# A change to a kernel

A Trainium2 kernel in Tile. Each change is traced through the code before it is run; then its result is given, and at the end why.

## The inputs

From the reference program:

~~~python
kernel_name = 'mk_adj_resnorm_d2_adj_512_bfedf4'
def setup_inputs(seed: int = 0):
    np.random.seed(seed)
    _w = jnp.asarray
    def _rec_inputs():
        import jax
        import jax.numpy as jnp
        _gk = jax.random.key(seed)
        x = -0.0003929 + 0.9999 * jax.random.normal(jax.random.fold_in(_gk, 1), (64, 256, 512), jnp.float32)
        _a = jax.random.bernoulli(jax.random.fold_in(_gk, 2), 0.125, (64, 256, 256))
        _a = jnp.logical_or(_a, jnp.swapaxes(_a, -1, -2))
        _a = jnp.logical_or(_a, jnp.eye(256, dtype=bool))
        _af = _a.astype(jnp.float32)
        _af = _af * jax.random.uniform(jax.random.fold_in(_gk, 3), (64, 256, 256), jnp.float32, 0.05, 1)
        adj = _af
        _nm = jnp.ones((64, 256), dtype=bool)
        nodemask = jnp.where(_nm, 1.0, 0.0).astype(jnp.float32)
        return x, adj, nodemask
    x, adj, nodemask = _rec_inputs()
    def _L0_gnn_setup():
        import jax, jax.numpy as jnp
        import numpy as np
        EPS = 1e-06
        key = jax.random.key(seed)
        k1, k2, k3 = jax.random.split(key, 3)
        B, N, F, O = (8, 4096, 512, 512)
        x = jax.random.normal(k1, (B, N, F), dtype=jnp.float32)
        adj = jax.random.uniform(k2, (B, N, N), dtype=jnp.float32)
        W = jax.random.normal(k3, (O, 2 * F), dtype=jnp.float32) * (1.0 / np.sqrt(2 * F))
        return {'x': x, 'adj': adj, 'W': W}
    _L0_gnn_all = _L0_gnn_setup()
    _L0_gnn_in = {k: v for k, v in _L0_gnn_all.items() if k in ('W', )}
    del _L0_gnn_all
    def _L1_gnn_setup():
        import jax, jax.numpy as jnp
        import numpy as np
        B, N, IN_DIM, ATT_DIM = (2, 8192, 512, 512)
        key = jax.random.key(seed)
        k1, k2, k3, k4 = jax.random.split(key, 4)
        X = jax.random.normal(k1, (B, N, IN_DIM), dtype=jnp.float32)
        adj = jax.random.uniform(k2, (B, N, N), dtype=jnp.float32)
        mask = jnp.ones((B, N), dtype=jnp.float32)
        Wqk = jax.random.normal(k3, (IN_DIM, 2 * ATT_DIM), dtype=jnp.float32) / np.sqrt(IN_DIM)
        Wv = jax.random.normal(k4, (IN_DIM, IN_DIM), dtype=jnp.float32) / np.sqrt(IN_DIM)
        return {'X': X, 'adj': adj, 'mask': mask, 'Wqk': Wqk, 'Wv': Wv}
    _L1_gnn_all = _L1_gnn_setup()
    _L1_gnn_in = {k: v for k, v in _L1_gnn_all.items() if k in ('Wqk', 'Wv', )}
    del _L1_gnn_all
    return {
        "x": x,
        "adj": adj,
        "nodemask": nodemask,
        "L0_gnn_W": _L0_gnn_in["W"],
        "L1_gnn_Wqk": _L1_gnn_in["Wqk"],
        "L1_gnn_Wv": _L1_gnn_in["Wv"],
    }
~~~

## The kernel

This version passes the check below. Lines that stand in the diff are not repeated here, as marked.

~~~python
# ... lines 1 to 5 stand in the diff
from concourse._compat import with_exitstack
from concourse.masks import make_identity
F32 = mybir.dt.float32
BF16 = mybir.dt.bfloat16
AF = mybir.ActivationFunctionType
OP = mybir.AluOpType
AX = mybir.AxisListType
P = 128
Q = 32
DEG_EPS = 1e-6
LN_EPS = 1e-5
A11, A21, A12, A22 = ((u, v) for u in range(2) for v in range(2))
S1, S2, S3, S4 = range(4)
class Side:
    def __init__(self, pool, name):
        self.pool, self.name = pool, name
        self.a = pool.tile([P, 2, 2, 2, 2, P], F32, name=name)
        self.s = self.i = None
    def open_sums(self):
        self.s = self.pool.tile([P, 2, 4, 2, P], F32, name=self.name + "_s")
        self.i = self.pool.tile([P, 4, 3, P], F32, name=self.name + "_i")
    def block(self, s, ks):
        return self.s[:, ks, s] if isinstance(s, int) else self.a[:, ks, s[0], :, s[1]]
    def chunk(self, s, k, e):
# ... lines 30 to 35 stand in the diff
    tc: tile.TileContext,
    x: bass.AP,
    x_t: bass.AP,
    adj: bass.AP,
    adj_t: bass.AP,
    mask_t: bass.AP,
    w_t: bass.AP,
    wqk_t: bass.AP,
    wv: bass.AP,
    out: bass.AP,
):
    nc = tc.nc
    B, N, F = x.shape
    A = wqk_t.shape[0] // 2
    NT, NF, NA = N // P, F // P, A // P
    H, HF = NF // 2, F // 2
    NP = B // 2
    assert NT == 2 and NF == 4 and B % 2 == 0
    inv_scale = 1.0 / float(A) ** 0.5
    nc.scalar.preload_act_table_set("natural_log_exp_and_others")
    const = ctx.enter_context(tc.tile_pool(name="const", bufs=1))
    pool = ctx.enter_context(tc.tile_pool(name="pool", bufs=1))
    small = ctx.enter_context(tc.tile_pool(name="small", bufs=4))
    psum = ctx.enter_context(tc.tile_pool(name="psum", bufs=1, space=bass.MemoryType.PSUM))
    dram = ctx.enter_context(tc.tile_pool(name="dram", bufs=2, space=bass.MemoryType.DRAM))
# ... lines 61 to 87 stand in the diff
    def load_adj(j):
        adjs[j] = pool.tile([P, 2, NT, N], F32, name="adj", bufs=2)
        for k in range(2):
            first(adjs[j][:, k], adj_t[2 * j + k].rearrange("(t p) i -> p t i", p=P))
    def load_rows(j):
        rows[j] = pool.tile([P, 2 * NT * F], F32, name="turn")[:, :2 * NT * N].rearrange(
            "p (k t n) -> p k t n", k=2, t=NT)
        for k in range(2):
            first(rows[j][:, k], adj[2 * j + k].rearrange("(t p) j -> p t j", p=P))
    def load_x(j):
        xs[j] = pool.tile([P, 2, NT, F], F32, name="x")
        for k in range(2):
            first(xs[j][:, k], x[2 * j + k].rearrange("(t p) f -> p t f", p=P))
    def load_xT(j):
        Xs[j] = Side(pool, "xT")
        for k in range(2):
            first(Xs[j].a[:, k].rearrange("p h e t n -> p (h e) (t n)"),
                   x_t[2 * j + k].rearrange("(c p) n -> p c n", p=P))
    w0 = const.tile([P, 2 * NF, F], F32, name="w0")
    w1 = const.tile([P, 2 * NF, F], F32, name="w1")
    setup = ExitStack()
    sp = setup.enter_context(tc.tile_pool(name="setup", bufs=1))
    wqk = sp.tile([P, 2 * NA, F], F32, name="wqk")
    for a in range(NA):
        src = wqk_t.rearrange("(h a p) f -> a p h f", p=P, h=2)[a]
        first(wqk.rearrange("p (h a) f -> a p h f", h=2)[a], src)
    w0_of = w_t.rearrange("(k h p) o -> k p h o", p=P, h=H)
    for k in (0, 2):
        first(w0[:, k * H:(k + 1) * H, :], w0_of[k])
    load_xT(0)
    for k in (3, 1):
        first(w0[:, k * H:(k + 1) * H, :], w0_of[k])
    load_adj(0)
    load_rows(0)
    load_x(0)
    mask_sb = const.tile([P, B, NT], F32, name="mask_sb")
    first(mask_sb, mask_t)
    first(w1[:, NF:, :], wv.rearrange("(c p) o -> p c o", p=P))
# ... lines 126 to 137 stand in the diff
               ones[:, None, :].to_broadcast([1, F // P, P]), start=True)
    for pair in banks:
        fill(pair)
    def weight_product(c, ps):
        def unit(a):
# ... lines 143 to 169 stand in the diff
        return sides
    def outer_sums(X, eng, ks=slice(0, 2)):
# ... lines 172 to 210 stand in the diff
        s = lambda r: X.i[:, r, n]
        lo, hi = w[:, :HF], w[:, HF:]
        fifth = []
# ... lines 214 to 263 stand in the diff
        def twice(ps, s, b, start=True):
            for k in range(2):
                mm(ps[:, k * HF:(k + 1) * HF], a[s][:, k], w[b][:, k], start=start and k == 0)
        def of(ps):
# ... lines 268 to 357 stand in the diff
        row = rows_w[j] = small.tile([P, P // Q, 2 * NT * Q], F32, name="row", bufs=1)
        d = rows_d.pop(j).rearrange("(a c) q -> a c q", c=Q)[:, :2 * NT, :]
# ... lines 360 to 437 stand in the diff
    def layer1(j, q, o, u, y):
# ... lines 439 to 479 stand in the diff
    pu, py, pf, pw = banks
    open1 = None
    late = None
    for j in range(NP):
# ... lines 484 to 490 stand in the diff
            load_adj(j)
            sumsA[j] = adj_sums(j)
        u, y, o = pf, py, pu
        ys[j] = pool.tile([P, 2, NT, F], F32, name="y")
        a1, a2, a3, a4, a5, a6, a7 = layer0(j, o, u, y)
        i = inner("P1", X, W0, pw[0], u, a1)
        k = inner("P5", X, W0, pw[1], y, a5)
        m = inner("P2", X, W0, pw[0], o, a2)
        p, q = pairs(u, X, S2, W0["T2"], a6), pairs(u, X, S3, W0["T3"], a7)
        r, s = pairs(y, X, S4, W0["B22"], a3), pairs(u, X, A22, W0["T4"], a4)
        if j == 0:
            f = weight_product(2, pu[0]) + weight_product(3, pu[1])
# ... lines 503 to 511 stand in the diff
            fetch_scores(j - 2)
# ... lines 513 to 543 stand in the diff
            k = inner("P2", Y, W1, y[0], o2, b2)
            run("s s j a b s j c d s j e k j g k f", s=s, j=jj, k=k, **g)
        if j + 1 < NP:
# ... lines 547 to 575 stand in the diff
    send_scores(j - 1)
    fetch_scores(j - 1)
    flush()
    sumsM[j] = adj_sums(j)
# ... lines 580 to 589 stand in the diff
    aggs[j] = late.tile([P, 2, NT, F], F32, name="agg")
    q = pool.tile([P, 2, NT, F], F32, name="y")[:, :, 0]
    b1, b2, b3, b4, b5, b6, b7, b8 = layer1(j, q, o, u, y)
    g = gather(sumsM.pop(j), T, aggs[j], pw[0], o[1], o[0])
    run("i a i b i c i d e f g", i=inner("P1", X, W1, pw[1], u, b1), **g)
    flush()
    vs[j] = [late.tile([P, NT, F], F32, name="v", bufs=2) for _ in range(2)]
    h, q = pairs(u, X, S2, W1["T2"], b6), pairs(u, X, S3, W1["T3"], b7)
    run("m h i h m h i h m q i q m q q i", m=inner("P2", X, W1, pw[1], o, b2), h=h, q=q,
        i=inner("P5", X, W1, pw[0], y, b5))
    b8()
    run("h h h h", h=pairs(u, X, A22, W1["T4"], b4))
    w = small.tile([P, 2, NT], F32, name="w", bufs=1)
    scale_scores(j, w)
    run("h h h h", h=pairs(y, X, S4, W1["B22"], b3))
    probs[j] = small.tile([P, 2, NT], F32, name="probs", bufs=2)
    for k in range(2):
        softmax_last(j, k, w, (pw, pu)[k])
    finish(j)
    flush()
def kernel(x, adj, nodemask, L0_gnn_W, L1_gnn_Wqk, L1_gnn_Wv):
    import numpy as np
    import concourse.bacc as bacc
    from concourse.bass_utils import run_bass_kernel_spmd
    B, N, F = x.shape
    nc = bacc.Bacc("TRN2", target_bir_lowering=False, num_devices=1, dynamic_dma_scratch_size=1024)
    given = {
        "x": np.ascontiguousarray(x),
        "x_t": np.ascontiguousarray(np.transpose(x, (0, 2, 1))),
        "adj": np.ascontiguousarray(adj),
        "adj_t": np.ascontiguousarray(np.transpose(adj, (0, 2, 1))),
        "mask_t": np.ascontiguousarray(np.transpose(np.reshape(nodemask, (B, N // P, P)), (2, 0, 1))),
        "w_t": np.ascontiguousarray(np.transpose(L0_gnn_W)),
        "wqk_t": np.ascontiguousarray(np.transpose(L1_gnn_Wqk)),
        "wv": np.ascontiguousarray(L1_gnn_Wv),
    }
    args = [nc.dram_tensor(n, a.shape, mybir.dt.from_np(a.dtype), kind="ExternalInput").ap()
            for n, a in given.items()]
    args.append(nc.dram_tensor("out", (B, N, F), F32, kind="ExternalOutput").ap())
    with tile.TileContext(nc) as tc:
        resnorm_kernel(tc, *args)
    r = run_bass_kernel_spmd(nc, [given], core_ids=[0])
    return r.results[0]["out"]
~~~

## The check

Each version is built for the chip and then run in the instruction-level simulator with its race detector on. The run must end, and the outputs must be finite and agree with the reference within bounds. A version can fail by a data race, a semaphore race, a deadlock, NaN or inf, wrong values, a read of memory that it has not written, or a refusal by the build. The simulator fills memory that was never written with NaN and refuses most reads of bytes that still belong to an earlier tile. Tile gives a tile its slot at its first write; tiles of one tag take their slots in the order in which the code first writes them, while other ready work may be reordered; a deadlock over slots is found when the kernel is built. The race detector takes semaphore waits and drains, with what follows from them, as order. Queue order serves between TensorE's matmuls and transposes, except in the row-tile case below; on another engine it does not order a compute instruction's write after an earlier compute instruction's read, whatever the distance. It also counts as data races, when nothing orders them, two engines on one PSUM bank and 32-partition quadrant, reads included; two matmuls from different row tiles of one tiling mode into one bank and quadrant; and two Pool instructions in which different Q7 cores both read or both write the same 16 partitions, the cores being counted from each operand's start partition. A wait on an engine's compute instruction covers its earlier compute instructions. Most reads of SBUF or PSUM bytes last written under another tensor's name are refused, padding included.

## Change 1, to the kernel above

~~~diff
--- before.py
+++ after.py
@@ -1,5 +1,5 @@
 from collections import deque
-from contextlib import ExitStack, nullcontext
+from contextlib import ExitStack
 import concourse.bass as bass
 import concourse.tile as tile
 from concourse import mybir
@@ -30,6 +30,17 @@
         return self.s[:, k, s, e] if isinstance(s, int) else self.a[:, k, s[0], e, s[1]]
     def first_row(self, k, e):
         return self.a[:, k, :, e, 0]
+class InOrder:
+    def __init__(self, tc, engine, clock, cost):
+        self.tc, self.engine, self.clock, self.cost, self.free = tc, engine, clock, cost, 0.0
+    def __getattr__(self, name):
+        def do(out, *args, **kwargs):
+            size = 1
+            for n in out.shape[1:]:
+                size *= n
+            self.free = max(self.free, self.clock[0]) + self.cost(name, size)
+            return self.tc.keep_in_program_order(getattr(self.engine, name)(out, *args, **kwargs))
+        return do
 @with_exitstack
 def resnorm_kernel(
     ctx: ExitStack,
@@ -61,27 +72,41 @@
     banks = [[psum.tile([P, F], F32, name=f"bank{2 * n + k}") for k in range(2)] for n in range(4)]
     (adjs, rows, xs, Xs, rdegs, sumsA, sumsM, owns, ys, zs, aggs, vs, x1Ts, scores, columns, rows_d, rows_w,
      probs) = ({} for _ in range(18))
-    late_work, spare = deque(), [0.0]
-    def tick(us):
-        spare[0] = min(spare[0] + us, 1.5)
-        while late_work and spare[0] > 0.0:
-            cost, work = late_work.popleft()
-            spare[0] -= cost
-            work()
-    def flush():
-        while late_work:
-            late_work.popleft()[1]()
-    def soon(us=0.7):
-        spare[0] -= us
+    clock, chains = [0.0], []
+    vec = InOrder(tc, nc.vector, clock, lambda name, n: 0.07 + n / 960)
+    act = InOrder(tc, nc.scalar, clock,
+                  lambda name, n: 0.07 + n / 1200 if name == "copy" else 0.2 + n / 1000)
+    gp = InOrder(tc, nc.gpsimd, clock, lambda name, n: 0.0)
+    room = {vec: 0.4, act: 0.3}
+    def queue(rank, name, *steps):
+        chains.append((rank, name, [clock[0]], deque(steps)))
+        chains.sort(key=lambda c: c[0])
+    def step(chain):
+        _, _, ready, steps = chain
+        eng, work = steps.popleft()
+        work()
+        ready[0] = eng.free + 0.3 if steps and steps[0][0] is not eng else 0.0
+        if not steps:
+            chains.remove(chain)
+    def tick():
+        while True:
+            for c in list(chains):
+                if c[2][0] <= clock[0] and c[3][0][0].free <= clock[0] + room[c[3][0][0]]:
+                    step(c)
+                    break
+            else:
+                return
+    def flush(*names):
+        for c in list(chains):
+            while c in chains and (not names or c[1] in names):
+                step(c)
     def run(order, **units):
         for name in order.split():
             units[name].pop(0)()
-    vector, places, tops = [None], [None], [None, None]
-    def behind(ins):
-        return tc.issue_after(ins) if ins else nullcontext()
+    places = [None]
     def mm(ps, a, b, start=False):
-        i = nc.tensor.matmul(ps, a, b, start=start, stop=True, skip_group_check=True)
-        tc.keep_in_program_order(i)
+        tc.keep_in_program_order(nc.tensor.matmul(ps, a, b, start=start, stop=True, skip_group_check=True))
+        clock[0] += 0.43 if tuple(ps.shape[1:]) == (F,) else 0.215
     def first(out, in_):
         return tc.keep_in_program_order(nc.sync.dma_start(out, in_))
     send = first
@@ -126,12 +151,12 @@
     ident = const.tile([P, P], F32, name="ident")
     make_identity(nc, ident)
     eps = const.tile([P, 1], F32, name="eps")
-    nc.vector.memset(eps, LN_EPS)
+    vec.memset(eps, LN_EPS)
     wide = [const.tile([P, Q], F32, name=f"wide{k}") for k in (0, 1)]
     for w in wide:
-        nc.vector.memset(w, 0.0)
+        vec.memset(w, 0.0)
     ones = const.tile([1, P], BF16, name="ones")
-    nc.vector.memset(ones, 1.0)
+    vec.memset(ones, 1.0)
     def fill(pair):
         for k in range(2):
             mm(pair[k].rearrange("p (a n) -> p a n", n=P), ones,
@@ -143,27 +168,28 @@
             def go():
                 mm(ps, wqk[:, a, c * P:(c + 1) * P], wqk[:, NA + a, :], start=(a == 0))
                 if a == NA - 1:
-                    nc.scalar.copy(w1[:, c, :], ps)
-                tick(0.85)
+                    act.copy(w1[:, c, :], ps)
+                tick()
             return go
         return [unit(a) for a in range(NA)]
-    def weight_sums(w, name):
+    def weight_sums(w, name, do):
         b11, b21, b12, b22 = (w[:, k * H:(k + 1) * H, :] for k in range(4))
         t1, t2, t4 = (const.tile([P, H, F], F32, name=f"{name}{k}") for k in (1, 2, 4))
         it = const.tile([P, 3, 3, HF], F32, name=f"{name}i")
         sides = {"B22": b22, "T2": t2, "T3": b12, "T4": t4}
-        nc.vector.tensor_sub(t1, b12, b11)
-        nc.vector.tensor_sub(t2, b22, t1)
-        nc.vector.tensor_sub(b12, b22, b12)
-        nc.vector.tensor_sub(t4, b21, t2)
+        sub = lambda *args: do(lambda: vec.tensor_sub(*args))
+        sub(t1, b12, b11)
+        sub(t2, b22, t1)
+        sub(b12, b22, b12)
+        sub(t4, b21, t2)
         both = w[:, :NF, :].rearrange("p (h e) f -> p h e f", h=2)
         for b, k in ((both, slice(0, 2)), (t1[:, None], slice(2, 3))):
             c11, c12, c21, c22 = (b[:, :, e, h * HF:(h + 1) * HF] for e in range(2) for h in range(2))
             i1, i2, i4 = (it[:, r, k] for r in range(3))
-            nc.vector.tensor_sub(i1, c12, c11)
-            nc.vector.tensor_sub(i2, c22, i1)
-            nc.vector.tensor_sub(c12, c22, c12)
-            nc.vector.tensor_sub(i4, c21, i2)
+            sub(i1, c12, c11)
+            sub(i2, c22, i1)
+            sub(c12, c22, c12)
+            sub(i4, c21, i2)
         for n, (p, b) in enumerate((("P1", b11), ("P2", b21), ("P5", t1))):
             sides[p] = {"B11": b[:, 0, :HF], "B21": b[:, 1, :HF], "B22": b[:, 1, HF:], "T3": b[:, 0, HF:],
                         "T1": it[:, 0, n], "T2": it[:, 1, n], "T4": it[:, 2, n]}
@@ -172,39 +198,46 @@
         if X.s is None:
             X.open_sums()
         a = lambda s: X.block(s, ks)
-        eng.tensor_add(a(S1), a(A21), a(A22))
-        eng.tensor_sub(a(S2), a(S1), a(A11))
-        eng.tensor_sub(a(S3), a(A11), a(A21))
-        eng.tensor_sub(a(S4), a(A12), a(S2))
-    def inner_sums(X, eng):
-        for ks, b in ((slice(0, 2), X.first_row), (slice(2, 3), lambda k, e: X.s[:, k, S1:S1 + 1, e])):
-            a11, a12, a21, a22 = (b(k, e) for k in range(2) for e in range(2))
-            i = [X.i[:, r, ks] for r in range(4)]
-            for to, op, c, d in ((i[0], OP.add, a21, a22), (i[1], OP.subtract, i[0], a11),
-                                 (i[2], OP.subtract, a11, a21), (i[3], OP.subtract, a12, i[1])):
-                tc.keep_in_program_order(eng.tensor_tensor(to, c, d, op=op))
+        return [(eng, lambda: eng.tensor_add(a(S1), a(A21), a(A22))),
+                (eng, lambda: eng.tensor_sub(a(S2), a(S1), a(A11))),
+                (eng, lambda: eng.tensor_sub(a(S3), a(A11), a(A21))),
+                (eng, lambda: eng.tensor_sub(a(S4), a(A12), a(S2)))]
+    def run_now(steps):
+        for _, work in steps:
+            work()
+    def inner_sums(X, eng, part):
+        if X.s is None:
+            X.open_sums()
+        ks, b = ((slice(0, 2), X.first_row), (slice(2, 3), lambda k, e: X.s[:, k, S1:S1 + 1, e]))[part]
+        a11, a12, a21, a22 = (b(k, e) for k in range(2) for e in range(2))
+        i = [X.i[:, r, ks] for r in range(4)]
+        for to, op, c, d in ((i[0], OP.add, a21, a22), (i[1], OP.subtract, i[0], a11),
+                             (i[2], OP.subtract, a11, a21), (i[3], OP.subtract, a12, i[1])):
+            eng.tensor_tensor(to, c, d, op=op)
     def adj_sums(j):
         a, s = adjs[j], pool.tile([P, 4, 2, P], F32, name="sa", bufs=2)
         a11, a21, a12, a22 = (a[:, :, t, h * P:(h + 1) * P] for t in range(2) for h in range(2))
-        nc.gpsimd.tensor_add(s[:, 0], a21, a22)
-        nc.gpsimd.tensor_sub(s[:, 1], s[:, 0], a11)
-        nc.gpsimd.tensor_sub(s[:, 2], a11, a21)
-        nc.gpsimd.tensor_sub(s[:, 3], a12, s[:, 1])
+        gp.tensor_add(s[:, 0], a21, a22)
+        gp.tensor_sub(s[:, 1], s[:, 0], a11)
+        gp.tensor_sub(s[:, 2], a11, a21)
+        gp.tensor_sub(s[:, 3], a12, s[:, 1])
         return {"A11": a11, "A12": a12, "A22": a22, "S1": s[:, 0], "S2": s[:, 1], "S3": s[:, 2], "S4": s[:, 3]}
     def mask_adj(j):
-        for k in range(2):
-            for t in range(NT):
-                nc.scalar.activation(adjs[j][:, k, t], adjs[j][:, k, t], AF.Copy,
-                                     scale=mask_sb[:, 2 * j + k, t:t + 1])
+        def mask(k, t):
+            act.activation(adjs[j][:, k, t], adjs[j][:, k, t], AF.Copy,
+                           scale=mask_sb[:, 2 * j + k, t:t + 1])
+        queue(4, "mask", *[(act, lambda k=k, t=t: mask(k, t)) for k in range(2) for t in range(NT)])
     def degrees(j):
         deg = small.tile([P, 2, NT], F32, name="deg")
+        rdeg = rdegs[j] = small.tile([P, 2, NT], F32, name="rdeg")
         r = rows.pop(j)
-        for k in range(2):
-            for t in range(NT):
-                nc.scalar.activation(r[:, k, t], r[:, k, t], AF.Copy, accum_out=deg[:, k, t:t + 1])
-        rdegs[j] = small.tile([P, 2, NT], F32, name="rdeg")
-        nc.vector.tensor_scalar(rdegs[j], deg, DEG_EPS, None, op0=OP.max)
-        nc.vector.reciprocal(rdegs[j], rdegs[j])
+        def degree(k, t):
+            act.activation(r[:, k, t], r[:, k, t], AF.Copy, accum_out=deg[:, k, t:t + 1])
+        def invert():
+            vec.tensor_scalar(rdeg, deg, DEG_EPS, None, op0=OP.max)
+            vec.reciprocal(rdeg, rdeg)
+        queue(3, "degrees", *[(act, lambda k=k, t=t: degree(k, t)) for k in range(2) for t in range(NT)],
+              (vec, invert))
     def inner(p, X, sides, w, q, done=lambda fifth: None):
         n, block = {"P1": (0, A11), "P2": (1, A12), "P5": (2, S1)}[p]
         b = sides[p]
@@ -214,50 +247,48 @@
         def first_two():
             mm(hi, s(0), b["T1"], start=True)
             mm(lo, X.chunk(block, 0, 0), b["B11"])
-            nc.scalar.copy(q[0][:, :HF], lo)
-            tick(0.85)
+            act.copy(q[0][:, :HF], lo)
+            tick()
         def second():
             mm(lo, s(1), b["T2"])
-            nc.scalar.copy(q[0][:, HF:], lo)
-            tick(0.43)
+            act.copy(q[0][:, HF:], lo)
+            tick()
         def third():
             mm(lo, s(2), b["T3"])
-            nc.scalar.copy(q[1].rearrange("p (h f) -> p h f", h=2),
+            act.copy(q[1].rearrange("p (h f) -> p h f", h=2),
                            lo[:, None, :].to_broadcast([P, 2, HF]))
             fifth.append(small.tile([P, HF], F32, name="fifth", bufs=3))
-            nc.scalar.copy(fifth[0], hi)
+            act.copy(fifth[0], hi)
             mm(q[0][:, :HF], X.chunk(block, 0, 1), b["B21"])
-            tick(0.85)
+            tick()
         def last_two():
             mm(q[1][:, :HF], X.chunk(block, 1, 1), b["T4"])
             mm(q[0][:, HF:], s(3), b["B22"])
             if p != "P2":
                 for k in range(2):
-                    vector[0] = nc.vector.tensor_add(q[k][:, HF:], q[k][:, HF:], fifth[0]).ins
-                soon(0.8)
+                    vec.tensor_add(q[k][:, HF:], q[k][:, HF:], fifth[0])
             done(fifth[0])
-            tick(0.85)
+            tick()
         return [first_two, second, third, last_two]
     def add_fifth(to, fifth):
-        return nc.vector.tensor_add(to, to, fifth[:, None, :].to_broadcast([P, 2, HF])).ins
+        return vec.tensor_add(to, to, fifth[:, None, :].to_broadcast([P, 2, HF]))
     def outer(ps, k, X, slot, b, done=None):
         def unit(e):
             def go():
                 mm(ps[k], X.chunk(slot, k, e), b[:, e])
                 if e == H - 1 and done:
                     done(k)
-                tick(0.85)
+                tick()
             return go
         return [unit(e) for e in range(H)]
     def sums_T(val):
         b11, b12, b21, b22 = (val[:, :, t, h * HF:(h + 1) * HF] for t in range(NT) for h in range(2))
         tv = pool.tile([P, 4, 2, HF], F32, name="tv")
         t1, t2, t3, t4 = (tv[:, r] for r in range(4))
-        nc.vector.tensor_sub(t1, b12, b11)
-        nc.vector.tensor_sub(t2, b22, t1)
-        nc.vector.tensor_sub(t3, b22, b12)
-        nc.vector.tensor_sub(t4, b21, t2)
-        soon(4.0)
+        vec.tensor_sub(t1, b12, b11)
+        vec.tensor_sub(t2, b22, t1)
+        vec.tensor_sub(t3, b22, b12)
+        vec.tensor_sub(t4, b21, t2)
         return {"B11": b11, "B21": b21, "B22": b22, "T1": t1, "T2": t2, "T3": t3, "T4": t4}
     def gather(a, w, dst, u, p5, p2):
         r11, r12, r21, r22 = (dst[:, :, t, h * HF:(h + 1) * HF] for t in range(NT) for h in range(2))
@@ -268,90 +299,86 @@
             return ps.rearrange("p (k f) -> p k f", k=2)
         def u1():
             twice(u, "A11", "B11")
-            nc.scalar.copy(r11, of(u))
-            tick(0.85)
+            act.copy(r11, of(u))
+            tick()
         def g2():
             twice(p2, "A12", "B21")
-            nc.vector.tensor_add(r11, of(p2), r11)
-            soon()
-            tick(0.85)
+            vec.tensor_add(r11, of(p2), r11)
+            tick()
         def g5():
             twice(p5, "S1", "T1")
-            tick(0.85)
+            tick()
         def u2():
             twice(u, "S2", "T2", start=False)
-            nc.scalar.copy(r12, of(u))
-            tick(0.85)
+            act.copy(r12, of(u))
+            tick()
         def u3():
             twice(u, "S3", "T3", start=False)
-            nc.scalar.copy(r22, of(u))
-            nc.vector.tensor_add(r22, of(p5), r22)
-            soon()
-            tick(0.85)
+            act.copy(r22, of(u))
+            vec.tensor_add(r22, of(p5), r22)
+            tick()
         def g3():
             twice(p5, "S4", "B22", start=False)
-            nc.vector.tensor_add(r12, of(p5), r12)
-            soon()
-            tick(0.85)
+            vec.tensor_add(r12, of(p5), r12)
+            tick()
         def u4():
             twice(u, "A22", "T4", start=False)
-            nc.scalar.copy(r21, of(u))
-            tick(0.85)
+            act.copy(r21, of(u))
+            tick()
         return dict(a=[u1], b=[g2], c=[g5], d=[u2], e=[u3], f=[g3], g=[u4])
     def layer_norm(src, mv, n):
+        rstd, shift = (small.tile([P, n], F32, name=x) for x in ("rstd", "shift"))
         def stats(t):
             st = small.tile([P, 6], F32, name="st")
-            nc.vector.bn_stats(st, src[:, t])
-            nc.vector.bn_aggr(mv[:, t], st)
-        def scale():
-            rstd = small.tile([P, n], F32, name="rstd")
-            nc.scalar.activation(rstd, mv[:, :, 1], AF.Ln, bias=eps)
-            nc.scalar.activation(rstd, rstd, AF.Exp, scale=-0.5)
-            shift = small.tile([P, n], F32, name="shift")
-            nc.vector.scalar_tensor_tensor(shift, mv[:, :, 0], -1.0, rstd, op0=OP.mult, op1=OP.mult)
-            for t in range(n):
-                nc.scalar.activation(src[:, t], src[:, t], AF.Identity, bias=shift[:, t:t + 1],
-                                     scale=rstd[:, t:t + 1])
-        return [(0.8, lambda t=t: stats(t)) for t in range(n)], [(0.2, scale)]
-    def norm0(j, after=None):
+            vec.bn_stats(st, src[:, t])
+            vec.bn_aggr(mv[:, t], st)
+        def factor():
+            act.activation(rstd, mv[:, :, 1], AF.Ln, bias=eps)
+            act.activation(rstd, rstd, AF.Exp, scale=-0.5)
+        def shifts():
+            vec.scalar_tensor_tensor(shift, mv[:, :, 0], -1.0, rstd, op0=OP.mult, op1=OP.mult)
+        def scale(t):
+            act.activation(src[:, t], src[:, t], AF.Identity, bias=shift[:, t:t + 1], scale=rstd[:, t:t + 1])
+        return [(vec, lambda t=t: stats(t)) for t in range(n)], [(act, factor), (vec, shifts)] + [
+            (act, lambda t=t: scale(t)) for t in range(n)]
+    def norm0(j):
         own, z, rdeg = owns[j], zs.pop(j), rdegs.pop(j)
         x1Ts[j] = Side(pool, "x1T")
-        work = []
-        def combine(k, t):
+        sq = []
+        def scaled(k, t):
             o = own[:, k, t]
-            with behind(after):
-                nc.vector.scalar_tensor_tensor(o, z[:, k, t], rdeg[:, k, t:t + 1], o, op0=OP.mult, op1=OP.add)
-            nc.vector.scalar_tensor_tensor(o, o, 0.0, xs[j][:, k, t], op0=OP.max, op1=OP.add)
+            vec.scalar_tensor_tensor(o, z[:, k, t], rdeg[:, k, t:t + 1], o, op0=OP.mult, op1=OP.add)
+        def residual(k, t):
+            o = own[:, k, t]
+            vec.scalar_tensor_tensor(o, o, 0.0, xs[j][:, k, t], op0=OP.max, op1=OP.add)
+        def turn(k, t):
+            if not sq:
+                sq.append(pool.tile([P, 2 * NT * F], F32, name="turn").rearrange(
+                    "p (b k c t q) -> p b k c t q", b=P // Q, k=2, c=NF, t=NT))
+            vec.transpose(sq[0][:, :, k, :, t].rearrange("p b c q -> p c b q"), own[:, k, t])
+        def place(r):
+            to = x1Ts[j].a.rearrange("f k h e t (a q) -> f (k h e t) a q", q=Q)
+            for n in r:
+                a, b = n // (P // Q), n % (P // Q)
+                send(to[b * Q:(b + 1) * Q, :, a],
+                     sq[0][a * Q:(a + 1) * Q, b].rearrange("p k c t q -> p (k c t) q"))
+        places[0] = place
         for k in range(2):
             mv = small.tile([P, NT, 2], F32, name="mv")
             stats, scale = layer_norm(own[:, k], mv, NT)
+            work = []
             for t in range(NT):
-                work += [(1.5, lambda k=k, t=t: combine(k, t)), stats[t]]
-            work += scale
-        if j < NP - 1:
-            work.append((0.0, lambda: late_work.extendleft(reversed(transpose_rows(j)))))
-        late_work.extend(work)
-    def transpose_rows(j):
-        sq = pool.tile([P, 2 * NT * F], F32, name="turn").rearrange(
-            "p (b k c t q) -> p b k c t q", b=P // Q, k=2, c=NF, t=NT)
-        to = x1Ts[j].a.rearrange("f k h e t (a q) -> f (k h e t) a q", q=Q)
-        def turn(k, t):
-            nc.vector.transpose(sq[:, :, k, :, t].rearrange("p b c q -> p c b q"), owns[j][:, k, t])
-        def place(r):
-            for n in r:
-                a, b = n // (P // Q), n % (P // Q)
-                send(to[b * Q:(b + 1) * Q, :, a], sq[a * Q:(a + 1) * Q, b].rearrange("p k c t q -> p (k c t) q"))
-        places[0] = place
-        return [(0.7, lambda k=k, t=t: turn(k, t)) for k in range(2) for t in range(NT)]
+                work += [(vec, lambda k=k, t=t: scaled(k, t)), (vec, lambda k=k, t=t: residual(k, t)), stats[t]]
+            turns = [(vec, lambda k=k, t=t: turn(k, t)) for t in range(NT)] if j < NP - 1 else []
+            queue(1, "norm", *work, *scale, *turns)
     def scale_scores(j, to):
-        nc.vector.scalar_tensor_tensor(to, scores.pop(j), inv_scale, mask_sb[:, 2 * j:2 * j + 2, :],
+        vec.scalar_tensor_tensor(to, scores.pop(j), inv_scale, mask_sb[:, 2 * j:2 * j + 2, :],
                                        op0=OP.mult, op1=OP.mult)
     def send_scores(j):
         w = columns[j] = wide[j % 2]
         scale_scores(j, w[:, :2 * NT].rearrange("p (k t) -> p k t", k=2))
         turned = small.tile([P, Q], F32, name="turned", bufs=2)
-        nc.vector.transpose(turned, w)
-        soon(0.4)
+        vec.transpose(turned, w)
         d = rows_d[j] = dram.tile([P, Q], F32, name="d")
         send(d, turned)
     def fetch_scores(j):
@@ -360,78 +387,73 @@
         send(row, d.rearrange("a c q -> a (c q)").partition_broadcast(P))
     def softmax(j):
         w, row = columns.pop(j), rows_w.pop(j)
-        top = small.tile([P, 2], F32, name="top")
+        top, total = (small.tile([P, 2], F32, name=x) for x in ("top", "total"))
         rk = row.rearrange("p a (k c) -> p k a c", k=2)
-        nc.vector.reduce_max(top, rk, axis=AX.XY, negate=True)
-        total = small.tile([P, 2], F32, name="total")
         p = probs[j] = small.tile([P, 2, NT], F32, name="probs", bufs=2)
-        for k in range(2):
-            nc.scalar.activation(rk[:, k], rk[:, k], AF.Exp, bias=top[:, k:k + 1],
-                                 accum_out=total[:, k:k + 1])
-            tops[1] = nc.scalar.activation(p[:, k], w[:, k * NT:(k + 1) * NT], AF.Exp, bias=top[:, k:k + 1]).ins
-        nc.vector.reciprocal(total, total)
-        tops[0] = nc.vector.tensor_tensor(p, p, total[:, :, None].to_broadcast([P, 2, NT]), op=OP.mult).ins
+        def exp(k):
+            act.activation(rk[:, k], rk[:, k], AF.Exp, bias=top[:, k:k + 1], accum_out=total[:, k:k + 1])
+            act.activation(p[:, k], w[:, k * NT:(k + 1) * NT], AF.Exp, bias=top[:, k:k + 1])
+        def divide():
+            vec.reciprocal(total, total)
+            vec.tensor_tensor(p, p, total[:, :, None].to_broadcast([P, 2, NT]), op=OP.mult)
+            finish(j)
+        queue(0, "softmax", (vec, lambda: vec.reduce_max(top, rk, axis=AX.XY, negate=True)),
+              (act, lambda: exp(0)), (act, lambda: exp(1)), (vec, divide))
     def finish(j):
         v, x1 = vs[j], owns.pop(j)
-        work = []
         def add(k, t):
-            nc.vector.scalar_tensor_tensor(v[k][:, t], v[k][:, t], probs[j][:, k, t:t + 1], x1[:, k, t],
-                                           op0=OP.mult, op1=OP.add)
-        def store(k):
+            vec.scalar_tensor_tensor(v[k][:, t], v[k][:, t], probs[j][:, k, t:t + 1], x1[:, k, t],
+                                     op0=OP.mult, op1=OP.add)
+        def last(k, scale):
+            scale()
             first(out[2 * j + k].rearrange("(t p) f -> p t f", p=P), v[k])
         for k in range(2):
             mv = small.tile([P, NT, 2], F32, name="mv")
             stats, scale = layer_norm(v[k], mv, NT)
+            work = []
             for t in range(NT):
-                work += [(0.7, lambda k=k, t=t: add(k, t)), stats[t]]
-            work += scale + [(0.0, lambda k=k: store(k))]
-        late_work.extend(work)
+                work += [(vec, lambda k=k, t=t: add(k, t)), stats[t]]
+            queue(2, "finish", *work, *scale[:-1], (act, lambda k=k, scale=scale: last(k, scale[-1][1])))
     def turn_last(X, x1, k, ps):
         for t in range(NT):
             for c in range(NF):
                 tc.keep_in_program_order(
                     nc.tensor.transpose(ps[t][:, c * P:(c + 1) * P], x1[:, k, t, c * P:(c + 1) * P], ident))
-            copy = nc.scalar.copy if t else nc.vector.tensor_copy
+            copy = act.copy if t else vec.tensor_copy
             copy(X.a[:, k, :, :, t].rearrange("p h e m -> p (h e) m"), ps[t].rearrange("p (c m) -> p c m", c=NF))
     def softmax_last(j, k, w, ps):
         wr = ps[0][:1, :N]
         for t in range(NT):
             tc.keep_in_program_order(nc.tensor.transpose(wr[:, t * P:(t + 1) * P], w[:, k, t:t + 1], ident))
         top = small.tile([1, 1], F32, name="top1", bufs=2)
-        nc.vector.reduce_max(top, wr, axis=AX.X, negate=True)
+        vec.reduce_max(top, wr, axis=AX.X, negate=True)
         e = small.tile([P, HF], F32, name="fifth", bufs=3)[:1]
         total = small.tile([1, 1], F32, name="total1", bufs=2)
-        nc.scalar.activation(e, wr, AF.Exp, bias=top, accum_out=total)
-        nc.vector.reciprocal(total, total)
-        nc.vector.tensor_scalar(e, e, total, None, op0=OP.mult)
+        act.activation(e, wr, AF.Exp, bias=top, accum_out=total)
+        vec.reciprocal(total, total)
+        vec.tensor_scalar(e, e, total, None, op0=OP.mult)
         for t in range(NT):
             tc.keep_in_program_order(
                 nc.tensor.transpose(ps[1][:, t:t + 1], e[:, t * P:(t + 1) * P], ident[:1, :1]))
-        nc.vector.tensor_copy(probs[j][:, k], ps[1][:, :NT])
+        vec.tensor_copy(probs[j][:, k], ps[1][:, :NT])
     def layer0(j, o, u, y):
         own, yt = owns[j], ys[j]
         def after_p1(fifth):
             for k in range(2):
-                nc.scalar.copy(own[:, k, 0], u[k])
+                act.copy(own[:, k, 0], u[k])
         def after_p2(fifth):
             for k in range(2):
-                with behind(tops[0]):
-                    nc.vector.tensor_add(own[:, k, 0], o[k], own[:, k, 0])
+                vec.tensor_add(own[:, k, 0], o[k], own[:, k, 0])
             add_fifth(own[:, :, 0, HF:], fifth)
-            soon(2.1)
         def after_p6(k):
-            nc.scalar.copy(yt[:, k, 0], u[k])
+            act.copy(yt[:, k, 0], u[k])
         def after_p7(k):
-            with behind(tops[1]):
-                nc.scalar.copy(yt[:, k, 1], u[k])
-            with behind(tops[0]):
-                vector[0] = nc.vector.tensor_add(yt[:, k, 1], y[k], yt[:, k, 1]).ins
-            soon()
+            act.copy(yt[:, k, 1], u[k])
+            vec.tensor_add(yt[:, k, 1], y[k], yt[:, k, 1])
         def after_p4(k):
-            nc.scalar.copy(own[:, k, 1], u[k])
+            act.copy(own[:, k, 1], u[k])
         def after_p3(k):
-            nc.vector.tensor_add(yt[:, k, 0], y[k], yt[:, k, 0])
-            soon()
+            vec.tensor_add(yt[:, k, 0], y[k], yt[:, k, 0])
         def after_p5(fifth):
             pass
         return after_p1, after_p2, after_p3, after_p4, after_p5, after_p6, after_p7
@@ -439,41 +461,38 @@
         agg = aggs[j]
         sc = scores[j] = small.tile([P, 2, NT], F32, name="scores", bufs=3)
         def dot(a, k, t):
-            nc.vector.scalar_tensor_tensor(a, a, 1.0, agg[:, k, t], op0=OP.mult, op1=OP.mult,
+            vec.scalar_tensor_tensor(a, a, 1.0, agg[:, k, t], op0=OP.mult, op1=OP.mult,
                                            accum_out=sc[:, k, t:t + 1])
-            soon()
         def after_p1(fifth):
             for k in range(2):
-                nc.scalar.copy(q[:, k], u[k])
+                act.copy(q[:, k], u[k])
         def after_p2(fifth):
             for k in range(2):
-                vector[0] = nc.vector.tensor_add(q[:, k], o[k], q[:, k]).ins
+                vec.tensor_add(q[:, k], o[k], q[:, k])
             add_fifth(q[:, :, HF:], fifth)
-            soon(2.1)
         def after_p6(k):
-            nc.scalar.copy(vs[j][k][:, 0], u[k])
+            act.copy(vs[j][k][:, 0], u[k])
         def after_p7(k):
-            nc.scalar.copy(vs[j][k][:, 1], u[k])
+            act.copy(vs[j][k][:, 1], u[k])
         def after_p5(fifth):
             for k in range(2):
-                nc.vector.tensor_add(vs[j][k][:, 1], y[k], vs[j][k][:, 1])
-            soon(1.4)
+                vec.tensor_add(vs[j][k][:, 1], y[k], vs[j][k][:, 1])
         def after_agg():
             for k in range(2):
                 dot(q[:, k], k, 0)
         def after_p4(k):
             dot(u[k], k, 1)
         def after_p3(k):
-            nc.vector.tensor_add(vs[j][k][:, 0], y[k], vs[j][k][:, 0])
-            soon()
+            vec.tensor_add(vs[j][k][:, 0], y[k], vs[j][k][:, 0])
         return after_p1, after_p2, after_p3, after_p4, after_p5, after_p6, after_p7, after_agg
     def pairs(ps, X, slot, b, done):
         return outer(ps, 0, X, slot, b, done) + outer(ps, 1, X, slot, b, done)
     wp = banks[2]
     run("m m m m n n n n", m=weight_product(0, wp[0]), n=weight_product(1, wp[1]))
-    W0 = weight_sums(w0, "t0_")
-    outer_sums(Xs[0], nc.vector)
-    inner_sums(Xs[0], nc.gpsimd)
+    W0 = weight_sums(w0, "t0_", lambda work: work())
+    run_now(outer_sums(Xs[0], vec))
+    inner_sums(Xs[0], gp, 0)
+    inner_sums(Xs[0], gp, 1)
     sumsA[0] = adj_sums(0)
     degrees(0)
     W1 = None
@@ -484,7 +503,7 @@
         if j == 1:
             setup.close()
             late = ctx.enter_context(tc.tile_pool(name="late", bufs=1))
-            W1 = weight_sums(w1, "t1_")
+            W1 = weight_sums(w1, "t1_", lambda work: queue(9, "w1", (vec, work)))
         X = Xs.pop(j)
         owns[j] = pool.tile([P, 2, NT, F], F32, name="own", bufs=3)
         if j > 0:
@@ -503,9 +522,11 @@
             run("i f k f i f k f i f k i f k f f", i=i, k=k, f=f)
         elif j == 1:
             run("i k i k i k i k", i=i, k=k)
+            flush("norm")
             places[0](range(16))
         else:
             run("f i f k", i=i, k=k, f=open1)
+            flush("norm")
             places[0](range(2))
             send_scores(j - 2)
             places[0](range(2, 5))
@@ -513,31 +534,29 @@
             places[0](range(5, 16))
             run("i f k f i f k i f k", i=i, k=k, f=open1)
         if j > 0:
+            flush("mask")
             sumsM[j - 1] = adj_sums(j - 1)
             load_x(j)
             if j + 1 < NP:
                 load_rows(j + 1)
-        run("m p p m p p", m=m, p=p)
+        run("m p p m", m=m, p=p)
         if j > 1:
-            with tc.issue_after(vector[0]):
-                softmax(j - 2)
-            soon(1.5)
-            finish(j - 2)
-        run("m q q q q m", m=m, q=q)
+            softmax(j - 2)
+        run("p p m q q q q m", m=m, p=p, q=q)
         if j > 0:
-            with tc.issue_after(vector[0]):
-                outer_sums(x1Ts[j - 1], nc.vector)
-                inner_sums(x1Ts[j - 1], nc.gpsimd)
-            soon(3.4)
+            Y = x1Ts.pop(j - 1)
+            inner_sums(Y, gp, 0)
+            queue(1, "sums", *outer_sums(Y, vec), (vec, lambda: inner_sums(Y, gp, 1)))
         run("r r r r", r=r)
         T = sums_T(ys[j])
+        if 0 < j < NP - 1:
+            degrees(j + 1)
         zs[j] = pool.tile([P, 2, NT, F], F32, name="z")
         g = gather(sumsA.pop(j), T, zs[j], pw[1], y[1], y[0])
         if j == 0:
             run("s s a b s c d s e g f", s=s, **g)
         else:
             u2, o2, y2 = o, pf, y
-            Y = x1Ts.pop(j - 1)
             aggs[j - 1] = late.tile([P, 2, NT, F], F32, name="agg")
             b1, b2, b3, b4, b5, b6, b7, b8 = layer1(j - 1, ys[j][:, :, 0], o2, u2, y2)
             jj = inner("P1", Y, W1, pw[0], u2, b1)
@@ -547,29 +566,28 @@
             load_xT(j + 1)
             if j == 0:
                 load_rows(1)
-        flush()
+                degrees(1)
+            run_now(outer_sums(Xs[j + 1], gp))
+            inner_sums(Xs[j + 1], gp, 0)
+            inner_sums(Xs[j + 1], gp, 1)
+        flush("finish", "sums", "degrees", "w1")
         if j > 0:
             vs[j - 1] = [late.tile([P, NT, F], F32, name="v", bufs=2) for _ in range(2)]
-        mask_adj(j)
-        if j + 1 < NP:
-            outer_sums(Xs[j + 1], nc.gpsimd)
-            inner_sums(Xs[j + 1], nc.gpsimd)
-            degrees(j + 1)
-        if j > 0:
             T = sums_T(owns[j - 1])
             g = gather(sumsM.pop(j - 1), T, aggs[j - 1], pw[0], o2[1], o2[0])
             h, q = pairs(u2, Y, S2, W1["T2"], b6), pairs(u2, Y, S3, W1["T3"], b7)
             n = inner("P5", Y, W1, pw[1], y2, b5)
             open1 = pairs(u2, Y, A22, W1["T4"], b4) + pairs(y2, Y, S4, W1["B22"], b3)
             run("k h h n k", k=k, h=h, n=n)
-            norm0(j, vector[0])
+            norm0(j)
+            mask_adj(j)
             run("h h a n b q d q n c q e q p n g p f", h=h, n=n, q=q, p=open1, **g)
-            flush()
             b8()
             py, pu = pu, py
         else:
             norm0(0)
-            flush()
+            mask_adj(0)
+            flush("norm")
     j = NP - 1
     X = x1Ts[j]
     run("f f f f f f", f=open1)
@@ -580,10 +598,10 @@
     T = sums_T(owns[j])
     for k in range(2):
         turn_last(X, owns[j], k, (pf, pw)[k])
-        outer_sums(X, nc.vector, slice(k, k + 1))
-    inner_sums(X, nc.gpsimd)
+        run_now(outer_sums(X, vec, slice(k, k + 1)))
+    inner_sums(X, gp, 0)
+    inner_sums(X, gp, 1)
     softmax(j - 1)
-    finish(j - 1)
     for pair in (pf, pw):
         fill(pair)
     u, o, y = pf, pu, py
~~~

### Trace

1. The hunks, in order.
- `InOrder` wraps vector, scalar and gpsimd. Every call goes through `keep_in_program_order`, and `free` advances by an estimated cost.
- `late_work`/`spare` become ranked `chains`, `queue`, `step`, `tick()`, `flush(*names)`. `mm` advances `clock` by 0.43 for an output of shape (F,), else 0.215.
- `weight_sums` gains `do`; tiles `t1_1`, `t1_2`, `t1_4`, `t1_i`, and `w1` in place.
- `outer_sums` returns steps, and `inner_sums` is split in two parts (tags `xT_s`, `xT_i`, `x1T_s`, `x1T_i`).
- `mask_adj`, `degrees`, `layer_norm`, `norm0`, `softmax`, `finish` become chains (tags `turn`, `rdeg`, `st`, `v`).
- `issue_after` edges and `soon` are removed.
- The loop: W1 is queued at j = 1, `flush("norm")` comes before the `places` calls, `flush("mask")` before `adj_sums`, and `flush("finish", "sums", "degrees", "w1")` after the big run. In the tail, `softmax(j - 1)` is queued.

2. Mechanics of the queue. A chain's step is emitted by `tick` only if `c[2][0] <= clock[0] and c[3][0][0].free <= clock[0] + room[...]`, with room 0.4 for `vec`. Until then its instruction does not exist in the program. `flush` with names emits only chains of those names. So each deferred producer must be emitted before its consumer by a tick or a flush that reaches its chain. Equality in `chains.remove(chain)` is harmless, because only the finished chain has an empty deque. Hashing `InOrder` uses the default identity hash, so `room` works.

3. Tag `turn`, one slot: rows[0], rows[1], sq0, rows[2], and so on. Does any first write come before the older tile's readers on the same queue? `load_rows(1)` is emitted at the end of j = 0, and `flush(... "degrees" ...)` follows before `norm0(0)`. The sq tile is allocated inside `turn`, after that flush. At j = 1 `places[0](range(16))` precedes `load_rows(j + 1)`. The reads of sq0 are therefore emitted before the write of rows[2]. That order closes it; at j = 31 there are no turns.

4. `adj` in place. `mask_adj(j)` writes `adjs[j]`. Its readers include the unmasked `sumsA[j]` gather, emitted before, and `adj_sums(j - 1)` after `flush("mask")`. The last pair is masked by the tail's `flush()`, then `sumsM[j] = adj_sums(j)`. Closed by those flushes.

5. `rdeg` and x. `norm0` reads `rdegs.pop(j)`; `degrees(j + 1)` is queued at 0 < j < NP - 1 and flushed by name in the same trip, while `degrees(1)` is flushed at j = 0. `load_x(j)` follows `flush("norm")`, so the residual read of `xs[j - 1]` is already emitted. Both hold.

6. W1. `W1 = weight_sums(w1, "t1_", lambda work: queue(9, "w1", (vec, work)))` emits nothing; it makes twelve one-step chains of the lowest rank. Their first reader is `jj = inner("P1", Y, W1, pw[0], u2, b1)`, in `run("s s j a b s j c d s j e k j g k f", ...)` of the same trip j = 1. Its first unit does `mm(hi, s(0), b["T1"], start=True)`, and `T1` is `it[:, 0, 0]` of `t1_i`. The flush naming "w1" stands after that run. Do the ticks emit the twelve steps in time?

7. Backlog D = `vec.free` − `clock` at the start of j = 1. Trip 0 ends with `norm0(0)`, `mask_adj(0)`, `flush("norm")`, with no matmul between. A vector op of 512 elements costs 0.07 + 512/960 = 0.603. Per (k, t): scaled 0.603, residual 0.603, `bn_stats` 0.076 and `bn_aggr` 0.072 (the out sizes are 6 and 2), transpose 0.603, sum 1.957. Four of these are 7.83; two shifts add 0.14. So D ≥ 7.97, since `free` starts each op from at least `clock`.

8. Clock from there to the first `j` unit. `inner` costs 0.43 + 0.215 + 0.43 + 0.43 = 1.505.
- `i k i k i k i k`: 3.01.
- m, four p, four q: 1.505 + 3.44 = 4.945.
- four r: 1.72.
- `s s`: 0.86.

The total is 10.535.

9. Immediate vector work over the same span: P1 and P5 fifth-adds, 2 × 0.337 each, 1.35; `after_p2` 3 × 0.603 = 1.81; `after_p7` 2 × 0.603 = 1.21; `sums_T` 4 × 0.603 = 2.41. D by stages:
- after i and k: 7.97 + 1.35 − 3.01 = 6.31.
- after m, p, q: 6.31 + 3.02 − 4.945 = 4.38.
- after r: 2.66.
- after `sums_T`: 5.07.
- after `s s`: 4.21.

D never reaches 0.4, so no vector chain runs by a tick in this span. The rank-1 "sums" chain would go first anyway. The named flushes on the way, "norm" and "mask", do not include "w1".

10. Could the order of emission be repaired later? Dependencies follow the emitted order: Tile tracks them per instruction as it is traced. The matmul reading `t1_i` comes with no earlier write, so no read-after-write edge exists. The later subtractions are only writes after that read. `t1_i` is given its slot at its first write, which is still to come. The read is therefore of a tile never written. The second unit reads `T2` of `t1_i`, and `third` reads `T3` from `w1` not yet updated in place, which would be wrong data too.

11. "sums" of Y: `jj` and P2 use `X.i` rows n = 0 and 1 only, made by `inner_sums(Y, gp, 0)` at once. The S1-based row and the S2, S3 blocks are used after `flush("sums")`. No fault there.

12. Softmax, later. `finish(j - 2)` is queued only inside `divide`, and no flush in the loop names "softmax". If D stays above 0.4 through trip 2, `vs[j - 1]` (tag `v`, two slots) is first written by `after_p6` before the readers of `vs[j - 2]` are emitted on the same in-order scalar queue. That would be a slot cycle. It is a second possible fault, depending on the same estimate, in a later trip.

13. Weighing. The W1 read at j = 1 follows from Python-side arithmetic fixed by shapes, so it holds on every schedule and comes before the softmax question of j = 2. The forecast is a read of a tile that nothing has written yet, refused when it is traced or when it is simulated. The residual doubt is whether a build treats the missing first write as a slot deadlock or some other refusal.

Verdict before the run: it reads memory that it has not written, or goes out of bounds (chance of passing: 5 in 100).

### Result

The version deadlocked.

~~~text
DeadlockException: Deadlock detected!
Tile adj_996 (needed by I-997, InstDMACopy from kernel.py::111) is waiting for a slot of tag 'adj' (without tag= or offset=, a tile's tag is its name) of pool 'pool' (bufs=2); all of that tag's slots are held by adj_370, adj_661.
Tile v_915 (needed by I-929, InstTensorCopy from kernel.py::42) is waiting for a slot of tag 'v' (without tag= or offset=, a tile's tag is its name) of pool 'late' (bufs=2); all of that tag's slots are held by v_582, v_583.
If the tiles on a line above must be live at the same time, raise bufs= for their tag or give some of them another tag.
  line 647, in kernel: with tile.TileContext(nc) as tc:
~~~

## Trying a fix

Step 12 found it: v_915, wanted by I-929, waits for v_582 and v_583, whose last uses sit in `finish(0)`, behind the unflushed `softmax(0)`. The adj_996 line follows from that stall. `flush` also skips chains queued while it runs, and step 6's early W1 read stands.

~~~diff
--- before.py
+++ after.py
@@ -98,7 +98,9 @@
                 return
     def flush(*names):
-        for c in list(chains):
-            while c in chains and (not names or c[1] in names):
-                step(c)
+        while True:
+            due = [c for c in chains if not names or c[1] in names]
+            if not due:
+                return
+            step(due[0])
     def run(order, **units):
         for name in order.split():
@@ -557,4 +559,5 @@
             run("s s a b s c d s e g f", s=s, **g)
         else:
+            flush("w1")
             u2, o2, y2 = o, pf, y
             aggs[j - 1] = late.tile([P, 2, NT, F], F32, name="agg")
@@ -571,5 +574,5 @@
             inner_sums(Xs[j + 1], gp, 0)
             inner_sums(Xs[j + 1], gp, 1)
-        flush("finish", "sums", "degrees", "w1")
+        flush("softmax", "finish", "sums", "degrees")
         if j > 0:
             vs[j - 1] = [late.tile([P, NT, F], F32, name="v", bufs=2) for _ in range(2)]
~~~

Softmax now queues `finish` inside the same flush, which goes on until no named chain is left, so the old `v` readers precede the new writes, in the tail too. `flush("w1")` puts the twelve subtractions before `jj`. No tile or buffer is added. The remaining risk is another late producer or slot cycle that the deadlock hid, perhaps in left-out lines; the flushes by name make that unlikely. Chance of passing: 83 in 100.

The patched version passed the check.

The pass shows that the deadlock is gone; the patched version was not run on a chip. The patch cures it, since `finish` is now emitted before its slots are reused. It gives up part of the spreading: softmax may be forced out before `vs[j - 1]` is made, and the W1 subtractions before `jj`. No run tested the `flush("w1")` line or the new loop alone, so the W1 read remains unproven.

## Why change 1 failed

The check's slot rule decides: a tile's slot must be freed by the older tile's last readers, and `keep_in_program_order` lets none of them overtake a write emitted earlier on the same engine. Before the change, `finish(j - 2)` put its work straight into `late_work` and a bare `flush()` emptied it before `vs[j - 1]` was written. The tail's `finish(j - 1)` was likewise queued before its `flush()`.

On a chip. The build stops while the instructions are being ordered, so no program exists and nothing reaches a chip.

The trace in hindsight. Step 13 went wrong in its ranking. It put the W1 read first because it "comes before the softmax question of j = 2". That is trip order, but a deadlock over slots is found when the kernel is built, before any simulated read. The build's message names no `t1_` tile.

Step 12 described the real cycle but stopped at "If D stays above 0.4 through trip 2". Carrying the sums of steps 7 to 9 on to the flush of trip 2 was the way to settle it. It also did not ask whether `for c in list(chains)` would see the finish chains that `divide` adds. No flush in the loop of change 1 names `softmax`, so that question bears on the tail's bare `flush()` and not on the cycle that the message names.

Step 9 leaves out the two `after_p3` adds of the `r` units, 1.21 in all. They only raise D, so its conclusion stands. The W1 fault is likely real, but no run showed it. The patched version does not have it, because `flush("w1")` stands before the run containing `jj`.

To carry over. When work becomes deferred chains emitted by a time estimate, sum estimated work against clock over several trips, and check that the flushes, named or bare, also reach chains queued by other chains before a slot is reused. Rank a slot cycle found at build ahead of a fault met only in simulation.
